# Bounding the number of routing-list scatter DMAs in flight on the Pool queue, with two alternating completion semaphores

A Trainium2 kernel in raw Bass, reviewed for correctness before it was run.

## The reference

~~~python
import numpy as np
import jax
import jax.numpy as jnp
def _softmax(x, axis=-1):
    return jax.nn.softmax(x, axis=axis)
def _gelu(x):
    return jax.nn.gelu(x, approximate=True)
def _silu(x):
    return jax.nn.silu(x)
def _sigmoid(x):
    return jax.nn.sigmoid(x)
def _layernorm(x, axis=-1, eps=1e-05):
    m = jnp.mean(x, axis=axis, keepdims=True)
    v = jnp.var(x, axis=axis, keepdims=True)
    return (x - m) / jnp.sqrt(v + eps)
def _scatter_add(tgt, idx, src, axis=0):
    return tgt.at[idx].add(src)
def _segment_sum(src, seg, n):
    return jax.ops.segment_sum(src, seg, n)
kernel_name = 'mk_xattn_ffn_d2_seqx_r2_1b20c8'
def setup_inputs(seed: int=0):
    np.random.seed(seed)
    _w = jnp.asarray
    def _rec_inputs():
        import jax
        import jax.numpy as jnp
        _rk = jax.random.key(seed)
        x = -0.0003929 + 0.9999 * jax.random.normal(jax.random.fold_in(_rk, 1), (8, 512, 512), jnp.float32)
        _lenS = 512 - jax.random.randint(jax.random.fold_in(_rk, 7), (8,), 0, max(1, 512 // 4) + 1, jnp.int32)
        _lenS2 = 120 - jax.random.randint(jax.random.fold_in(_rk, 8), (8,), 0, max(1, 120 // 4) + 1, jnp.int32)
        _ctx_1024P = jax.random.normal(jax.random.fold_in(_rk, 11), (8, 16, 512), jnp.float32)
        _ctx_1024c = jax.random.dirichlet(jax.random.fold_in(_rk, 511), 0.3 * jnp.ones((16,), jnp.float32), (8, 120))
        _ctx_1024t = jnp.einsum('bsk,bkd->bsd', _ctx_1024c, _ctx_1024P)
        _ctx_1024t = _ctx_1024t * jax.lax.rsqrt(jnp.mean(jnp.square(_ctx_1024t)) + 1e-12) * 0.953939
        ctx_1024 = 2.81802e-05 + 1.00001 * (_ctx_1024t + 0.3 * jax.random.normal(jax.random.fold_in(_rk, 611), (8, 120, 512), jnp.float32))
        return (x, ctx_1024)
    x, ctx_1024 = _rec_inputs()
    def _L0_xattn_setup():
        import jax, jax.numpy as jnp
        import numpy as np
        EMBED = 512
        B, I, J = (8, 1024, 1024)
        SCALE = EMBED ** (-0.5)
        key = jax.random.key(seed)
        ks = jax.random.split(key, 5)
        s = EMBED ** (-0.5)
        return {'q_in': jax.random.normal(ks[0], (B, I, EMBED), dtype=jnp.float32), 'k_v': jax.random.normal(ks[1], (B, J, EMBED), dtype=jnp.float32), 'Wq': jax.random.normal(ks[2], (EMBED, EMBED), dtype=jnp.float32) * s, 'bq': jnp.zeros((EMBED,), dtype=jnp.float32), 'Wk': jax.random.normal(ks[3], (EMBED, EMBED), dtype=jnp.float32) * s, 'bk': jnp.zeros((EMBED,), dtype=jnp.float32), 'Wv': jax.random.normal(ks[4], (EMBED, EMBED), dtype=jnp.float32) * s, 'bv': jnp.zeros((EMBED,), dtype=jnp.float32)}
    _L0_xattn_all = _L0_xattn_setup()
    _L0_xattn_in = {k: v for k, v in _L0_xattn_all.items() if k in ('Wq', 'bq', 'Wk', 'bk', 'Wv', 'bv')}
    del _L0_xattn_all
    def _L0_ffn_setup():
        import jax, jax.numpy as jnp
        import numpy as np
        INT8_MAX = 127.0
        def _absmax_scale(x, axes):
            amax = jnp.max(jnp.abs(x), axis=axes, keepdims=True)
            return jnp.maximum(amax, 1e-12) / INT8_MAX
        key = jax.random.key(seed)
        k1, k2 = jax.random.split(key)
        lhs = jax.random.normal(k1, (4, 4096, 512), dtype=jnp.float32)
        rhs = jax.random.normal(k2, (512, 512), dtype=jnp.float32)
        return {'lhs': lhs, 'rhs': rhs}
    _L0_ffn_all = _L0_ffn_setup()
    _L0_ffn_in = {k: v for k, v in _L0_ffn_all.items() if k in ('rhs',)}
    del _L0_ffn_all
    def _L1_xattn_setup():
        import jax, jax.numpy as jnp
        import numpy as np
        D_MODEL = 512
        N_HEADS = 16
        HEAD_DIM = D_MODEL // N_HEADS
        key = jax.random.key(seed)
        k1, k2, k3, k4, k5, k6 = jax.random.split(key, 6)
        B, T_q, T_kv = (4, 512, 2048)
        s = 1.0 / np.sqrt(D_MODEL)
        return {'query': jax.random.normal(k1, (B, T_q, D_MODEL), dtype=jnp.float32), 'kv_source': jax.random.normal(k2, (B, T_kv, D_MODEL), dtype=jnp.float32), 'w_q': jax.random.normal(k3, (D_MODEL, D_MODEL), dtype=jnp.float32) * s, 'w_k': jax.random.normal(k4, (D_MODEL, D_MODEL), dtype=jnp.float32) * s, 'w_v': jax.random.normal(k5, (D_MODEL, D_MODEL), dtype=jnp.float32) * s, 'w_o': jax.random.normal(k6, (D_MODEL, D_MODEL), dtype=jnp.float32) * s}
    _L1_xattn_all = _L1_xattn_setup()
    _L1_xattn_in = {k: v for k, v in _L1_xattn_all.items() if k in ('w_q', 'w_k', 'w_v', 'w_o')}
    del _L1_xattn_all
    def _L1_ffn_setup():
        import jax, jax.numpy as jnp
        import numpy as np
        B, S, H = (2, 1024, 512)
        E_DYN, E_FIX = (8, 1)
        I_DYN, I_FIX = (256, 1024)
        TOP_K = 4
        TOP_P = 0.75
        JITTER_EPS = 0.1
        CAPACITY_FACTOR = 1.25
        MIN_CAPACITY = 4
        def _sparse_mixer(scores):
            T = scores.shape[0]
            rows = jnp.arange(T)
            masked_scores = scores
            mults, sels = ([], [])
            for _ in range(TOP_K):
                thr = jnp.max(masked_scores, axis=-1, keepdims=True)
                sel = jnp.argmax(masked_scores, axis=-1)
                factor = jnp.maximum(jnp.abs(scores), jnp.abs(thr))
                jmask = (thr - scores) / factor > 2.0 * JITTER_EPS
                gates = jax.nn.softmax(jnp.where(jmask, -jnp.inf, masked_scores), axis=-1)
                mult = jnp.take_along_axis(gates, sel[:, None], axis=-1)[:, 0]
                masked_scores = masked_scores.at[rows, sel].set(-jnp.inf)
                mults.append(mult)
                sels.append(sel)
            return (jnp.stack(mults, axis=-1), jnp.stack(sels, axis=-1))
        key = jax.random.key(seed)
        k = jax.random.split(key, 8)
        sc = 0.02
        return {'hidden_states': jax.random.normal(k[0], (B, S, H), jnp.float32), 'gate_w': jax.random.normal(k[1], (E_DYN + E_FIX, H), jnp.float32) * sc, 'dyn_gate_w': jax.random.normal(k[2], (E_DYN, I_DYN, H), jnp.float32) * sc, 'dyn_up_w': jax.random.normal(k[3], (E_DYN, I_DYN, H), jnp.float32) * sc, 'dyn_down_w': jax.random.normal(k[4], (E_DYN, H, I_DYN), jnp.float32) * sc, 'sh_gate_w': jax.random.normal(k[5], (E_FIX, I_FIX, H), jnp.float32) * sc, 'sh_up_w': jax.random.normal(k[6], (E_FIX, I_FIX, H), jnp.float32) * sc, 'sh_down_w': jax.random.normal(k[7], (E_FIX, H, I_FIX), jnp.float32) * sc}
    _L1_ffn_all = _L1_ffn_setup()
    _L1_ffn_in = {k: v for k, v in _L1_ffn_all.items() if k in ('gate_w', 'dyn_gate_w', 'dyn_up_w', 'dyn_down_w', 'sh_gate_w', 'sh_up_w', 'sh_down_w')}
    del _L1_ffn_all
    return {'x': x, 'ctx_1024': ctx_1024, 'L0_xattn_Wq': _L0_xattn_in['Wq'], 'L0_xattn_bq': _L0_xattn_in['bq'], 'L0_xattn_Wk': _L0_xattn_in['Wk'], 'L0_xattn_bk': _L0_xattn_in['bk'], 'L0_xattn_Wv': _L0_xattn_in['Wv'], 'L0_xattn_bv': _L0_xattn_in['bv'], 'L0_ffn_rhs': _L0_ffn_in['rhs'], 'L1_xattn_w_q': _L1_xattn_in['w_q'], 'L1_xattn_w_k': _L1_xattn_in['w_k'], 'L1_xattn_w_v': _L1_xattn_in['w_v'], 'L1_xattn_w_o': _L1_xattn_in['w_o'], 'L1_ffn_gate_w': _L1_ffn_in['gate_w'], 'L1_ffn_dyn_gate_w': _L1_ffn_in['dyn_gate_w'], 'L1_ffn_dyn_up_w': _L1_ffn_in['dyn_up_w'], 'L1_ffn_dyn_down_w': _L1_ffn_in['dyn_down_w'], 'L1_ffn_sh_gate_w': _L1_ffn_in['sh_gate_w'], 'L1_ffn_sh_up_w': _L1_ffn_in['sh_up_w'], 'L1_ffn_sh_down_w': _L1_ffn_in['sh_down_w']}
def reference(x, ctx_1024, L0_xattn_Wq, L0_xattn_bq, L0_xattn_Wk, L0_xattn_bk, L0_xattn_Wv, L0_xattn_bv, L0_ffn_rhs, L1_xattn_w_q, L1_xattn_w_k, L1_xattn_w_v, L1_xattn_w_o, L1_ffn_gate_w, L1_ffn_dyn_gate_w, L1_ffn_dyn_up_w, L1_ffn_dyn_down_w, L1_ffn_sh_gate_w, L1_ffn_sh_up_w, L1_ffn_sh_down_w):
    import jax
    import jax.numpy as jnp
    def _L0_xattn_ref(q_in, k_v, Wq, bq, Wk, bk, Wv, bv):
        import jax, jax.numpy as jnp
        import numpy as np
        EMBED = 512
        B, I, J = (8, 1024, 1024)
        SCALE = EMBED ** (-0.5)
        q = q_in @ Wq + bq
        k = k_v @ Wk + bk
        v = k_v @ Wv + bv
        sim = jnp.einsum('bid,bjd->bij', q, k) * SCALE
        attn = jax.nn.softmax(sim, axis=-1)
        out = jnp.einsum('bij,bjd->bid', attn, v)
        return out
    def _L0_ffn_ref(lhs, rhs):
        import jax, jax.numpy as jnp
        import numpy as np
        INT8_MAX = 127.0
        def _absmax_scale(x, axes):
            amax = jnp.max(jnp.abs(x), axis=axes, keepdims=True)
            return jnp.maximum(amax, 1e-12) / INT8_MAX
        lhs_scale = _absmax_scale(lhs, (2,))
        rhs_scale = _absmax_scale(rhs, (0,))
        q_lhs = jnp.clip(jnp.round(lhs / lhs_scale), -INT8_MAX, INT8_MAX).astype(jnp.int8)
        q_rhs = jnp.clip(jnp.round(rhs / rhs_scale), -INT8_MAX, INT8_MAX).astype(jnp.int8)
        acc = jax.lax.dot_general(q_lhs, q_rhs, (((2,), (0,)), ((), ())), preferred_element_type=jnp.int32)
        return acc.astype(jnp.float32) * lhs_scale * rhs_scale
    def _L1_xattn_ref(query, kv_source, w_q, w_k, w_v, w_o):
        import jax, jax.numpy as jnp
        import numpy as np
        D_MODEL = 512
        N_HEADS = 16
        HEAD_DIM = D_MODEL // N_HEADS
        B, T_q, _ = query.shape
        T_kv = kv_source.shape[1]
        q = (query @ w_q.T).reshape(B, T_q, N_HEADS, HEAD_DIM)
        k = (kv_source @ w_k.T).reshape(B, T_kv, N_HEADS, HEAD_DIM)
        v = (kv_source @ w_v.T).reshape(B, T_kv, N_HEADS, HEAD_DIM)
        scale = HEAD_DIM ** (-0.5)
        attn = jax.nn.softmax(jnp.einsum('bqhd,bkhd->bhqk', q, k) * scale, axis=-1)
        out = jnp.einsum('bhqk,bkhd->bqhd', attn, v).reshape(B, T_q, D_MODEL)
        return out @ w_o.T
    def _L1_ffn_ref(hidden_states, gate_w, dyn_gate_w, dyn_up_w, dyn_down_w, sh_gate_w, sh_up_w, sh_down_w):
        import jax, jax.numpy as jnp
        import numpy as np
        B, S, H = (2, 1024, 512)
        E_DYN, E_FIX = (8, 1)
        I_DYN, I_FIX = (256, 1024)
        TOP_K = 4
        TOP_P = 0.75
        JITTER_EPS = 0.1
        CAPACITY_FACTOR = 1.25
        MIN_CAPACITY = 4
        def _sparse_mixer(scores):
            T = scores.shape[0]
            rows = jnp.arange(T)
            masked_scores = scores
            mults, sels = ([], [])
            for _ in range(TOP_K):
                thr = jnp.max(masked_scores, axis=-1, keepdims=True)
                sel = jnp.argmax(masked_scores, axis=-1)
                factor = jnp.maximum(jnp.abs(scores), jnp.abs(thr))
                jmask = (thr - scores) / factor > 2.0 * JITTER_EPS
                gates = jax.nn.softmax(jnp.where(jmask, -jnp.inf, masked_scores), axis=-1)
                mult = jnp.take_along_axis(gates, sel[:, None], axis=-1)[:, 0]
                masked_scores = masked_scores.at[rows, sel].set(-jnp.inf)
                mults.append(mult)
                sels.append(sel)
            return (jnp.stack(mults, axis=-1), jnp.stack(sels, axis=-1))
        Bv, Sv, Hv = hidden_states.shape
        T = Bv * Sv
        x = hidden_states.reshape(T, Hv)
        full_logits = x @ gate_w.T
        dyn_logits = full_logits[:, :E_DYN]
        probs = jax.nn.softmax(dyn_logits, axis=-1)
        sorted_p = jnp.sort(probs, axis=-1)[:, ::-1]
        csum = jnp.cumsum(sorted_p, axis=-1)
        dyn_k = jnp.minimum(jnp.sum(csum < TOP_P, axis=-1) + 1, TOP_K)
        mult, sel = _sparse_mixer(dyn_logits)
        slot_valid = jnp.arange(TOP_K)[None, :] < dyn_k[:, None]
        mult = jnp.where(slot_valid, mult, 0.0)
        rows = jnp.arange(T)
        rw = jnp.zeros((T, E_DYN), x.dtype).at[rows[:, None], sel].add(mult)
        rw = rw / jnp.sum(rw, axis=-1, keepdims=True)
        mask_dyn = (rw > 0).astype(jnp.int32)
        cap = max(int(np.ceil(T / E_DYN * CAPACITY_FACTOR)), MIN_CAPACITY)
        mask_dyn = mask_dyn * (jnp.cumsum(mask_dyn, axis=0) <= cap)
        expert_mask = jnp.concatenate([mask_dyn, jnp.ones((T, E_FIX), jnp.int32)], axis=-1)
        maskf = expert_mask.astype(x.dtype)
        gw = jax.nn.softmax(jnp.where(expert_mask == 0, -jnp.inf, full_logits), axis=-1)
        gd = rw * jnp.sum(gw[:, :E_DYN], axis=-1, keepdims=True)
        global_w = jnp.concatenate([gd, gw[:, E_DYN:]], axis=-1) * maskf
        g = jnp.einsum('th,eih->tei', x, dyn_gate_w)
        u = jnp.einsum('th,eih->tei', x, dyn_up_w)
        y_dyn = jnp.einsum('tei,ehi->teh', jax.nn.silu(g) * u, dyn_down_w)
        out = jnp.einsum('te,teh->th', global_w[:, :E_DYN], y_dyn)
        gs = jnp.einsum('th,fih->tfi', x, sh_gate_w)
        us = jnp.einsum('th,fih->tfi', x, sh_up_w)
        y_sh = jnp.einsum('tfi,fhi->tfh', jax.nn.silu(gs) * us, sh_down_w)
        out = out + jnp.einsum('tf,tfh->th', global_w[:, E_DYN:], y_sh)
        return out.reshape(Bv, Sv, Hv)
    x = x + _L0_xattn_ref(_layernorm(x, axis=-1), ctx_1024, L0_xattn_Wq, L0_xattn_bq, L0_xattn_Wk, L0_xattn_bk, L0_xattn_Wv, L0_xattn_bv)
    x = x + _L0_ffn_ref(_layernorm(x, axis=-1), L0_ffn_rhs)
    x = x + _L1_xattn_ref(_layernorm(x, axis=-1), ctx_1024, L1_xattn_w_q, L1_xattn_w_k, L1_xattn_w_v, L1_xattn_w_o)
    x = x + _L1_ffn_ref(_layernorm(x, axis=-1), L1_ffn_gate_w, L1_ffn_dyn_gate_w, L1_ffn_dyn_up_w, L1_ffn_dyn_down_w, L1_ffn_sh_gate_w, L1_ffn_sh_up_w, L1_ffn_sh_down_w)
    return x
_drawn_inputs = setup_inputs
def setup_inputs(seed=0):
    import zlib
    import numpy as np
    out = dict(_drawn_inputs(seed))
    spreads = {'L0_xattn_bq': (0.0, 0.336), 'L0_xattn_bk': (0.0, 0.8), 'L0_xattn_bv': (0.0, 0.1)}
    factors = {'L1_xattn_w_q': 6.261,
     'L1_xattn_w_k': 6.255,
     'L1_ffn_gate_w': 8.0,
     'L1_ffn_dyn_gate_w': 8.0,
     'L1_ffn_dyn_up_w': 8.0,
     'L1_ffn_dyn_down_w': 8.0,
     'L1_ffn_sh_gate_w': 8.0,
     'L1_ffn_sh_up_w': 8.0,
     'L1_ffn_sh_down_w': 8.0}
    for name, (base, spread) in spreads.items():
        noise = np.random.default_rng([zlib.crc32(name.encode()), seed]).standard_normal(out[name].shape)
        drawn = base * np.exp(spread * noise) if base else spread * noise
        out[name] = jnp.asarray(drawn.astype(out[name].dtype))
    for name, factor in factors.items():
        out[name] = (out[name] * factor).astype(out[name].dtype)
    return out
~~~

## The kernel before

This version passed the check below.

Parts that the change does not touch are left out, as marked.

~~~python
import concourse.bass as bass
from concourse import mybir
from contextlib import ExitStack
f32 = mybir.dt.float32
f16 = mybir.dt.float16
bf16 = mybir.dt.bfloat16
u32 = mybir.dt.uint32
ALU = mybir.AluOpType
ACT = mybir.ActivationFunctionType
AX = mybir.AxisListType
P = 128
B, S, D = 8, 512, 512
J = 120
T = B * S
NT = T // P
TB = S // P
KC = D // P
JB = B * J
HEADS, DH = 16, 32
HC = P // DH
E = 8
IE, IS = 256, 1024
CAP = 640
EPS = 1e-5
WS = 64.0
HS = 1.0 / 16
CT = CAP // P
WN = 2 * KC * IE + IE // P * D
PARTS = [slice(n * WN // 3, (n + 1) * WN // 3) for n in range(3)]
SC0 = float(D) ** -0.5
SC1 = float(DH) ** -0.5
PASSES = ((0, 0), (1, 0), (0, 1))
COPIES = 3
ROUND = 1.5 * 2.0 ** 23
# ... lines 35 to 43 left out
class Scope:
# ... lines 45 to 47 left out
    def sb(self, name, shape, dt=f32):
        return self.ctx.enter_context(self.nc.sbuf_tensor(self.stage + name, shape, dt))
    def ps(self, name, shape, dt=f32):
        return self.ctx.enter_context(self.nc.psum_tensor(self.stage + name, shape, dt))
    def sem(self, name):
        handle = self.nc.alloc_semaphore(self.stage + name)
# ... lines 54 to 103 left out
def front(nc, g, io):
    LEAD, LAG = 8, 7
    NH = JB // 2
    KN = HC * KC * J
    with ExitStack() as ctx:
# ... lines 109 to 181 left out
        j_mm, j_f, j_hi, j_lo = (m.sem(n) for n in ("j_mm", "j_f", "j_hi", "j_lo"))
        id0, ones_done, consts, rounds = m.sem("id0"), m.sem("ones_done"), m.sem("consts"), m.sem("rounds")
        r_s1, r_s2, r_q, r_dg, r_mm, r_out, r_bc, r_b = (
            m.sem(n) for n in ("r_s1", "r_s2", "r_q", "r_dg", "r_mm", "r_out", "r_bc", "r_b"))
# ... lines 186 to 193 left out
        NJ = len(jobs)
        REAL = ("v0", "m0", "k1", "v1")
        FIRST = -2
        def job_at(t):
            n = t - FIRST
            return n if 0 <= n < NJ else None
        def counted(kinds, n):
            return sum(kind in kinds for kind, _ in jobs[:n + 1])
        def last_of(kind, part):
            return max(n for n, (k, ix) in enumerate(jobs) if k == kind and (ix if isinstance(ix, int) else ix[1]) == part)
        def upto(kind, part):
            return counted(REAL, last_of(kind, part))
        def m0_parts(mm, h):
            return tuple(g.m0[:, part, mm, h * NH:(h + 1) * NH] for part in range(2))
# ... lines 208 to 218 left out
        SPLITS = ["L0_Wv", "L1_wvT", "L1_wkT", "L1_wqT", "L1_woT"]
# ... lines 220 to 224 left out
        with nc.Block() as block:
# ... lines 226 to 268 left out
            def _(pool):
                pool.memset(g.ident[:, :], 0.0).then_inc(id0, 1)
                pool.memset(ones, 1.0).then_inc(ones_done, 1)
                pool.memset(eps4[:, :], EPS).then_inc(consts, 1)
                pool.memset(half4[:, :], -0.5).then_inc(consts, 1)
                pool.memset(gain4[:, :], SC0 / WS).then_inc(consts, 1)
                pool.memset(g.half[:, :], -0.5).then_inc(consts, 1)
                pool.memset(g.eps[:, :], EPS).then_inc(consts, 1)
                pool.memset(g.one[:, :], 1.0).then_inc(consts, 1)
                pool.memset(g.ws[:, :], WS).then_inc(consts, 1)
                pool.wait_ge(id0, 1)
                pool.affine_select(out=g.ident[:, :], in_=g.ident[:, :], compare_op=ALU.not_equal, fill=1.0,
                                   base=0, pattern=[[-1, P]], channel_multiplier=1).then_inc(id0, 1)
                pool.wait_ge(consts, 7)
                def gains(k):
                    rows = slice(TB * (k % 2), TB * (k % 2) + TB)
# ... lines 285 to 323 left out
            def _(act):
# ... lines 325 to 361 left out
                def job_high(n):
# ... lines 363 to 365 left out
                    if kind == "v0":
                        act.wait_ge(j_f, counted(("v0",), n))
                        act.activation(hi, fstage[rows, n % 2, cols], ACT.Copy).then_inc(j_hi, 1)
                    elif kind == "m0":
                        act.wait_ge(j_mm, counted(REAL, n))
                        act.activation(hi, ps_j[rows, cols], ACT.Identity, bias=wcol[:, 1, ix[0]:ix[0] + 1]).then_inc(j_hi, 1)
                    else:
                        act.wait_ge(j_mm, counted(REAL, n))
                        act.activation(hi, ps_j[rows, cols], ACT.Copy, scale=1 / WS).then_inc(j_hi, 1)
                def rows_high(u):
# ... lines 376 to 451 left out
            def _(dve):
# ... lines 453 to 513 left out
                def job_first(n):
# ... lines 515 to 517 left out
                    if kind == "v0":
                        rows, cols = shape(kind)
                        dve.wait_ge(j_mm, counted(REAL, n))
                        if ix == 0:
                            dve.wait_ge(ctx_lo, 2)
                        dve.scalar_tensor_tensor(fstage[rows, n % 2, cols], ps_j[rows, cols], 1 / WS, bvb[rows, :], ALU.mult,
                                                 ALU.add).then_inc(j_f, 1)
                def job_low(n):
                    kind, ix = jobs[n]
                    rows, cols = shape(kind)
                    hi, lo = job_parts(kind, ix)
                    dve.wait_ge(j_hi, counted(REAL, n))
                    if kind == "v0":
                        dve.tensor_tensor(lo, fstage[rows, n % 2, cols], hi, ALU.subtract).then_inc(j_lo, 1)
# ... lines 532 to 671 left out
            def _(pe):
# ... lines 673 to 718 left out
                def job(n, half):
# ... lines 720 to 724 left out
                    if half == 0:
                        before = jobs[n - 1][0] if n else None
                        if before == "v0":
                            pe.wait_ge(j_f, counted(("v0",), n - 1))
                        elif before == "b":
                            pe.wait_ge(b_ok, 2)
                        elif before:
                            pe.wait_ge(j_lo, counted(REAL, n - 1))
                        if kind == "b":
                            bias_scores(1)
# ... lines 735 to 843 left out
def attention1(nc, g, io):
    LEAD, LAG = 6, 5
    PLACE = (1, 0, 2, 3)
# ... lines 847 to 1056 left out
                        return
                    act.wait_ge(c4["p_mm"], KC * u + c + 1)
                    need(act, c4["o_mm"], KC * (u - 1) + PLACE[c] + 1)
                    act.activation(pT[0:J, c, 0], ps_p[c % 2][0:J], ACT.Copy).then_inc(c4["p_hi"], 1)
                def exps(u, c):
                    if not live(u):
                        return
                    act.wait_ge(c4["max"], KC * u + c + 1)
                    need(act, s["inv"], u - 1)
                    need(act, c4["p_mm"], KC * (u - 1) + c + 1)
                    for h in range(HC):
                        n = c * HC + h
                        last = act.activation(prob[:, c, h, :], ps_s[c % 2][:, h, :], ACT.Exp, bias=nmax[:, u % 2, c, h:h + 1],
                                              accum_out=rsum[:, u % 2, n:n + 1])
                    last.then_inc(c4["exp"], 1)
                def query_high(u):
                    if live(u):
                        act.wait_ge(s["q_mm"], u + 1)
                        need(act, q_out[(u - 1) % 2], 16 * ((u - 1) // 2 + 1))
                        act.activation(qT[:, 0], ps_q[:, :, :], ACT.Copy, scale=SC1 / WS).then_inc(s["q_hi"], 1)
                def rows_high(u):
                    if live(u):
                        act.wait_ge(s["xt_mm"], u + 1)
                        need(act, s["q_mm"], u - 1)
                        act.activation(xT[:, u % 2, 0], ps_x[:, :, :], ACT.Copy).then_inc(s["xt_hi"], 1)
                def output_high(u):
                    if live(u):
                        act.wait_ge(s["o_tr"], u + 1)
                        need(act, s["y_mm"], u - 1)
                        act.activation(oT[:, u % 2, 0], ps_x[:, :, :], ACT.Copy).then_inc(s["o_hi"], 1)
                def gate_high(u):
                    if live(u):
                        act.wait_ge(s["g_tr"], u + 1)
                        need(act, s["l_mm"], u - 1)
                        need(act, gt_out[u % 2], 16 * (u // 2))
                        act.activation(gT[:, u % 2, 0], ps_g[:, :, :], ACT.Copy).then_inc(s["g_hi"], 1)
                def step(t):
                    prob_high(t - 1, 0)
                    query_high(t + 1)
                    rows_high(t + 2)
                    prob_high(t - 1, 1)
                    exps(t - 1, 3)
                    prob_high(t - 1, 2)
                    exps(t, 0)
                    exps(t, 1)
                    prob_high(t - 1, 3)
                    output_high(t - 2)
                    gate_high(t - 4)
                    exps(t, 2)
                    if t == NT + 1:
                        for n in range(2):
                            act.wait_ge(g.keys_in[n], 16 * COPIES * B // 2)
                        tokens(act, g, io, 0, 0, xs_in)
                    if t == 1:
                        act.wait_ge(gw_in, 16)
                        act.activation(gws[:, 0], gwf[:, :, :], ACT.Copy, scale=WS).then_inc(gw_hi, 1)
                steps(step)
                act.wait_ge(xs_in, 16 * TB)
            @block.tensor
            def _(pe):
                def scores(u, c):
                    if not live(u):
                        return
                    b = u // TB
                    if c == 0:
                        pe.wait_ge(q_in[u % 2], 16 * COPIES * (u // 2 + 1))
                    if c == 0 and u % TB == 0:
                        pe.wait_ge(g.keys_in[b % 2], 16 * COPIES * (b // 2 + 1))
                    need(pe, c4["exp"], KC * u + c - 1)
                    for h in range(HC):
                        last = pe.matmul(ps_s[c % 2][:, h, :], g.queries[0:3 * DH, u % 2, h, c * P:(c + 1) * P],
                                         g.keys[0:3 * DH, b % 2, h, c * J:(c + 1) * J], start=True, stop=True)
                    last.then_inc(c4["s_mm"], 1)
                def prob_transposed(u, c):
                    if not live(u):
                        return
                    pe.wait_ge(c4["exp"], KC * u + c + 1)
                    need(pe, c4["p_lo"], KC * u + c - 1)
                    for h in range(HC):
                        last = pe.transpose(ps_p[c % 2][0:J, h, :], prob[:, c, h, :], g.ident[:, :])
                    last.then_inc(c4["p_mm"], 1)
                def outputs(u, c):
                    if not live(u):
                        return
                    if c == PLACE.index(0):
                        need(pe, s["of"], u)
                    pe.wait_ge(c4["p_lo"], KC * u + c + 1)
                    for h in range(HC):
                        cols = slice((c * HC + h) * DH, (c * HC + h + 1) * DH)
                        for n, (a, b) in enumerate(((0, 0), (0, 1), (1, 0))):
                            last = pe.matmul(ps_o[:, cols], pT[0:J, c, a, h, :], g.v1[0:J, b, u // TB, cols],
                                             start=n == 0, stop=n == 2)
                    last.then_inc(c4["o_mm"], 1)
                def transposed(to, src):
                    for k in range(KC):
                        last = pe.transpose(to[:, k, :], src[:, k * P:(k + 1) * P], g.ident[:, :])
                    return last
                def rows_transposed(u):
                    if live(u):
                        pe.wait_ge(ln.ok, u + 1)
                        need(pe, s["xt_lo"], u)
                        need(pe, s["o_lo"], u - 4)
                        transposed(ps_x, ln.xn[:, u % 2]).then_inc(s["xt_mm"], 1)
                def queries(u, half):
                    if not live(u):
                        return
                    if half == 0:
                        pe.wait_ge(s["xt_lo"], u + 1)
                        need(pe, s["q_lo"], u)
                    for mm in (2 * half, 2 * half + 1):
                        last = matmuls(pe, ps_q[:, mm, :], lambda a, k: g.wq1[:, a, k, mm * P:(mm + 1) * P],
                                       lambda a, k: xT[:, u % 2, a, k, :])
                    if half == 1:
                        last.then_inc(s["q_mm"], 1)
                def output_transposed(u):
                    if live(u):
                        pe.wait_ge(s["of"], u + 1)
                        need(pe, s["o_lo"], u)
                        need(pe, s["xt_lo"], min(u + 5, NT))
                        need(pe, s["l_ok"], u - 2)
                        transposed(ps_x, of).then_inc(s["o_tr"], 1)
                def product(u, half):
                    if not live(u):
                        return
                    if half == 0:
                        pe.wait_ge(s["o_lo"], u + 1)
                        need(pe, s["x_new"], u)
                        need(pe, s["g_lo"], u - 1)
                    for k in (2 * half, 2 * half + 1):
                        for n, (a, b) in enumerate(PASSES):
                            last = pe.matmul(ps_y[:, :], oT[:, u % 2, a, k, :], g.wo1[:, b, k, :],
                                             start=k == 0 and n == 0, stop=k == KC - 1 and n == 2)
                    if half == 1:
                        last.then_inc(s["y_mm"], 1)
                def gate_transposed(u):
                    if live(u):
                        pe.wait_ge(lg.ok, u + 1)
                        need(pe, s["x_new"], min(u + 2, NT))
                        need(pe, s["g_lo"], u)
                        transposed(ps_g, lg.xn[:, u % 2]).then_inc(s["g_tr"], 1)
                def gate_logits(u):
                    if live(u):
                        pe.wait_ge(s["g_lo"], u + 1)
                        need(pe, s["xt_lo"], min(u + 8, NT))
                        need(pe, s["o_lo"], min(u + 3, NT))
                        need(pe, s["l_ok"], u)
                        pe.wait_ge(gw_lo, 1)
                        matmuls(pe, ps_l, lambda a, k: gT[:, u % 2, a, k, :], lambda a, k: gws[:, a, k, :]).then_inc(s["l_mm"], 1)
                def step(t):
                    outputs(t - 2, 0)
                    outputs(t - 2, 2)
                    prob_transposed(t - 1, 0)
                    scores(t - 1, 3)
                    outputs(t - 2, 3)
                    rows_transposed(t + 2)
                    prob_transposed(t - 1, 1)
                    scores(t, 0)
                    product(t - 3, 0)
                    prob_transposed(t - 1, 2)
                    gate_logits(t - 5)
                    queries(t + 2, 0)
                    scores(t, 1)
                    product(t - 3, 1)
                    prob_transposed(t - 1, 3)
                    outputs(t - 1, 1)
                    output_transposed(t - 2)
                    scores(t, 2)
                    gate_transposed(t - 4)
                    queries(t + 2, 1)
                steps(step)
TOPK = 4
TOP_P = 0.75
JITTER2 = 0.2
BIG = 1e30
OFF = float(1 << 20)
class Route:
    def __init__(self, m, g):
        A = lambda name: m.sb(name, [P, NT, E])
        V = lambda name: m.sb(name, [P, NT, 1])
        sm, alive, absl, rev, eq, pr, diff, fac, ex, keep = (
            A(n) for n in ("sm", "alive", "absl", "rev", "eq", "pr", "diff", "fac", "ex", "keep"))
        oh = [A(f"oh{k}") for k in range(TOPK)]
        rw, sel, pos, kept, wgt, slot = (A(n) for n in ("rw", "sel", "pos", "kept", "wgt", "slot"))
        cum0, cum1 = sm, absl
        thr = [V(f"thr{k}") for k in range(TOPK)]
        mult = [V(f"mult{k}") for k in range(TOPK)]
        mx, athr, z, z8, csum, valid, rsum, sd, sk = (
            V(n) for n in ("mx", "athr", "z", "z8", "csum", "valid", "rsum", "sd", "sk"))
        pk = [V(f"pk{k}") for k in range(1, TOPK)]
        full = m.sb("full", [P, NT, E + 1])
        selb = m.sb("selb", [P, NT, E], bf16)
        tri = m.sb("tri", [P, P], bf16)
        one = m.sb("one", [P, P], bf16)
        erow = m.sb("erow", [P, NT, E], mybir.dt.int32)
        token = m.sb("token", [P, NT, 1], mybir.dt.int32)
        blank = m.sb("blank", [P, E * CAP // P, 2], mybir.dt.int32)
        load = m.sb("load", [P, NT, TOPK, 2], u32)
        index = m.sb("index", [P, NT, TOPK], u32)
        counts = m.sb("counts", [P, 2, NT, E])
        done = m.sem("done")
        consts, exp_in, exp_out, sel_ok, count_mm, counted, lists, blank_out, listed = (
            m.sem(n) for n in ("consts", "exp_in", "exp_out", "sel_ok", "count_mm", "counted", "lists", "blank_out", "listed"))
        wide = lambda v: v[:, :, 0:1].to_broadcast([P, NT, E])
        def constants(pool, io):
            pool.iota(erow[:, :, :], pattern=[[0, NT], [1, E]], base=0, channel_multiplier=0).then_inc(consts, 1)
            pool.iota(token[:, :, :], pattern=[[P, NT], [0, 1]], base=0, channel_multiplier=1).then_inc(consts, 1)
            pool.iota(blank[:, :, 0:1].rearrange("p (e n) c -> p e n c", e=E),
                      pattern=[[0, E], [P, CAP // P], [0, 1]], base=T, channel_multiplier=1).then_inc(consts, 1)
            pool.memset(blank[:, :, 1:2], 0).then_inc(consts, 1)
            pool.memset(one[:, :], 1.0).then_inc(consts, 1)
            pool.wait_ge(consts, 5)
            pool.affine_select(out=tri[:, :], in_=one[:, :], compare_op=ALU.is_ge, fill=0.0, base=0,
                               pattern=[[1, P]], channel_multiplier=-1).then_inc(consts, 1)
            pool.wait_ge(consts, 6)
            pool.dma_start(io["lists"].rearrange("(n p) c -> p n c", p=P), blank[:, :, :].bitcast(u32)).then_inc(blank_out, 16)
            pool.wait_ge(blank_out, 16)
        def scatter(pool, io):
            pool.wait_ge(lists, 1)
            for t in range(NT):
                for k in range(TOPK):
                    pool.indirect_dma_start(
                        out=io["lists"], out_offset=bass.IndirectOffsetOnAxis(ap=index[:, t, k:k + 1], axis=0),
                        in_=load[:, t, k, :], in_offset=None, bounds_check=E * CAP - 1, oob_is_err=False) \
                        .then_inc(listed, 16)
            pool.wait_ge(listed, 16 * NT * TOPK)
        def exponentials(act, unit):
            if unit % 2 == 1 and unit < 2 * TOPK:
                act.wait_ge(exp_in, unit // 2 + 1)
                act.activation(ex[:, :, :], diff[:, :, :], ACT.Exp, scale=-1.0).then_inc(exp_out, 1)
            if unit == 2 * TOPK:
                for k in range(1, TOPK):
                    act.wait_ge(exp_in, TOPK + k)
                    act.activation(pk[k - 1][:, :, :], pk[k - 1][:, :, :], ACT.Exp).then_inc(exp_out, 1)
            if unit == 2 * TOPK + 5:
                act.wait_ge(exp_in, 2 * TOPK)
                act.activation(full[:, :, :], full[:, :, :], ACT.Exp).then_inc(exp_out, 1)
        def count(pe, bank):
            pe.wait_ge(consts, 6)
            pe.wait_ge(sel_ok, 1)
            pe.matmul(bank[:, 0], tri[:, :], selb[:, :, :], start=True, stop=True)
            pe.matmul(bank[:, 1], one[:, :], selb[:, :, :], start=True, stop=True).then_inc(count_mm, 1)
        def counted_wait(pe):
            pe.wait_ge(counted, 1)
        def pieces(dve, bank):
            chained = [0]
            def link(ins):
                chained[0] += 1
                ins.then_inc(done, 1)
                dve.wait_ge(done, chained[0])
            lg = g.logits[:, :, 0:E]
            tt, ts, stt = dve.tensor_tensor, dve.tensor_scalar, dve.scalar_tensor_tensor
            reduce = dve.tensor_reduce
            dve.wait_ge(consts, 6)
            link(dve.memset(alive[:, :, :], 1.0))
            link(dve.tensor_copy(sm[:, :, :], lg))
            link(stt(absl[:, :, :], lg, -1.0, lg, ALU.mult, ALU.max))
            link(ts(rev[:, :, :], erow[:, :, :], -1.0, float(E), ALU.mult, ALU.add))
            for k in range(TOPK):
                link(reduce(thr[k][:, :, :], sm[:, :, :], AX.X, ALU.max))
                link(tt(eq[:, :, :], sm[:, :, :], wide(thr[k]), ALU.is_equal))
                link(tt(pr[:, :, :], eq[:, :, :], rev[:, :, :], ALU.mult))
                link(reduce(mx[:, :, :], pr[:, :, :], AX.X, ALU.max))
                link(tt(oh[k][:, :, :], pr[:, :, :], wide(mx), ALU.is_equal))
                link(tt(fac[:, :, :], wide(thr[k]), lg, ALU.subtract))
                link(stt(athr[:, :, :], thr[k][:, :, :], -1.0, thr[k][:, :, :], ALU.mult, ALU.max))
                link(tt(keep[:, :, :], absl[:, :, :], wide(athr), ALU.max))
                link(stt(keep[:, :, :], keep[:, :, :], JITTER2, fac[:, :, :], ALU.mult, ALU.is_ge))
                link(tt(keep[:, :, :], keep[:, :, :], alive[:, :, :], ALU.mult))
                ts(diff[:, :, :], fac[:, :, :], 0.0, None, ALU.max).then_inc(exp_in, 1)
                yield
                dve.wait_ge(exp_out, k + 1)
                if k == 0:
                    link(reduce(z8[:, :, :], ex[:, :, :], AX.X, ALU.add))
                link(tt(keep[:, :, :], keep[:, :, :], ex[:, :, :], ALU.mult))
                link(reduce(z[:, :, :], keep[:, :, :], AX.X, ALU.add))
                link(dve.reciprocal(mult[k][:, :, :], z[:, :, :]))
                link(tt(alive[:, :, :], alive[:, :, :], oh[k][:, :, :], ALU.subtract))
                link(stt(sm[:, :, :], oh[k][:, :, :], -BIG, sm[:, :, :], ALU.mult, ALU.add))
                if k < TOPK - 1:
                    yield
            for k in range(1, TOPK):
                tt(pk[k - 1][:, :, :], thr[k][:, :, :], thr[0][:, :, :], ALU.subtract).then_inc(exp_in, 1)
            yield
            link(dve.reciprocal(z8[:, :, :], z8[:, :, :]))
            link(dve.tensor_copy(csum[:, :, :], z8[:, :, :]))
            link(tt(rw[:, :, :], oh[0][:, :, :], wide(mult[0]), ALU.mult))
            link(dve.tensor_copy(rsum[:, :, :], mult[0][:, :, :]))
            link(dve.tensor_copy(sel[:, :, :], oh[0][:, :, :]))
            for k in range(1, TOPK):
                link(ts(valid[:, :, :], csum[:, :, :], TOP_P, None, ALU.is_lt))
                dve.wait_ge(exp_out, TOPK + k)
                link(tt(pk[k - 1][:, :, :], pk[k - 1][:, :, :], z8[:, :, :], ALU.mult))
                link(tt(csum[:, :, :], csum[:, :, :], pk[k - 1][:, :, :], ALU.add))
                link(tt(mult[k][:, :, :], mult[k][:, :, :], valid[:, :, :], ALU.mult))
                link(tt(rsum[:, :, :], rsum[:, :, :], mult[k][:, :, :], ALU.add))
                link(tt(eq[:, :, :], oh[k][:, :, :], wide(mult[k]), ALU.mult))
                link(tt(rw[:, :, :], rw[:, :, :], eq[:, :, :], ALU.add))
                link(tt(eq[:, :, :], oh[k][:, :, :], wide(valid), ALU.mult))
                link(tt(sel[:, :, :], sel[:, :, :], eq[:, :, :], ALU.add))
                if k < TOPK - 1:
                    yield
            dve.tensor_copy(selb[:, :, :], sel[:, :, :]).then_inc(sel_ok, 1)
            link(dve.reciprocal(rsum[:, :, :], rsum[:, :, :]))
            link(tt(rw[:, :, :], rw[:, :, :], wide(rsum), ALU.mult))
            yield
            dve.wait_ge(count_mm, 1)
            dve.tensor_copy(counts[:, :, :, :], bank).then_inc(counted, 1)
            dve.wait_ge(counted, 1)
            link(dve.tensor_copy(cum0[:, :, :], counts[:, 1, :, :]))
            a, b, n = cum0, cum1, 1
            while n < NT:
                link(dve.tensor_copy(b[:, 0:n, :], a[:, 0:n, :]))
                link(tt(b[:, n:NT, :], a[:, n:NT, :], a[:, 0:NT - n, :], ALU.add))
                a, b, n = b, a, 2 * n
            link(tt(pos[:, :, :], a[:, :, :], counts[:, 1, :, :], ALU.subtract))
            link(tt(pos[:, :, :], pos[:, :, :], counts[:, 0, :, :], ALU.add))
            link(stt(kept[:, :, :], pos[:, :, :], float(CAP), sel[:, :, :], ALU.is_le, ALU.mult))
            yield
            link(ts(eq[:, :, :], kept[:, :, :], BIG, -BIG, ALU.mult, ALU.add))
            link(tt(full[:, :, 0:E], lg, eq[:, :, :], ALU.add))
            link(dve.tensor_copy(full[:, :, E:E + 1], g.logits[:, :, E:E + 1]))
            link(reduce(mx[:, :, :], full[:, :, :], AX.X, ALU.max))
            tt(full[:, :, :], full[:, :, :], mx[:, :, 0:1].to_broadcast([P, NT, E + 1]), ALU.subtract).then_inc(exp_in, 1)
            yield
            dve.wait_ge(exp_out, 2 * TOPK)
            link(reduce(z[:, :, :], full[:, :, :], AX.X, ALU.add))
            link(reduce(sd[:, :, :], full[:, :, 0:E], AX.X, ALU.add))
            link(dve.reciprocal(z[:, :, :], z[:, :, :]))
            link(ts(z[:, :, :], z[:, :, :], 1 / (WS * HS), None, ALU.mult))
            link(tt(g.gsh[:, :, :], full[:, :, E:E + 1], z[:, :, :], ALU.mult))
            link(tt(sd[:, :, :], sd[:, :, :], z[:, :, :], ALU.mult))
            link(tt(wgt[:, :, :], rw[:, :, :], wide(sd), ALU.mult))
            link(tt(wgt[:, :, :], wgt[:, :, :], kept[:, :, :], ALU.mult))
            yield
            link(stt(slot[:, :, :], erow[:, :, :], float(CAP), pos[:, :, :], ALU.mult, ALU.add))
            link(ts(slot[:, :, :], slot[:, :, :], -1.0 - OFF, None, ALU.add))
            link(tt(slot[:, :, :], slot[:, :, :], kept[:, :, :], ALU.mult))
            for k in range(TOPK):
                if k == TOPK // 2:
                    yield
                link(tt(eq[:, :, :], oh[k][:, :, :], slot[:, :, :], ALU.mult))
                link(reduce(sk[:, :, :], eq[:, :, :], AX.X, ALU.add))
                link(ts(index[:, :, k:k + 1], sk[:, :, :], OFF, None, ALU.add))
                link(tt(eq[:, :, :], oh[k][:, :, :], wgt[:, :, :], ALU.mult))
                link(reduce(load[:, :, k, 1:2].bitcast(f32), eq[:, :, :], AX.X, ALU.add))
                link(dve.tensor_copy(load[:, :, k, 0:1], token[:, :, :]))
            dve.tensor_copy(sk[:, :, :], sk[:, :, :]).then_inc(lists, 1)
            yield
        self.constants, self.scatter, self.exponentials = constants, scatter, exponentials
        self.count, self.counted_wait, self.pieces = count, counted_wait, pieces
def expert_weights(sp, g, io, e, c):
    to, done = g.ex_raw[:, c], g.ex_w_in[c]
    sp.dma_start(to[:, 0:KC * IE].rearrange("p (k n) -> p k n", k=KC),
                 io["dyn_gT"][e, :, :].rearrange("(k p) n -> p k n", p=P)).then_inc(done, 16)
    sp.dma_start(to[:, KC * IE:2 * KC * IE].rearrange("p (k n) -> p k n", k=KC),
                 io["dyn_uT"][e, :, :].rearrange("(k p) n -> p k n", p=P)).then_inc(done, 16)
    sp.dma_start(to[:, 2 * KC * IE:WN].rearrange("p (k n) -> p k n", k=IE // P),
                 io["dyn_dT"][e, :, :].rearrange("(k p) n -> p k n", p=P)).then_inc(done, 16)
def gather_rows(pool, g, io, e):
    for n in range(CT):
        pool.indirect_dma_start(
            out=g.ex_rows[:, e % 2, n, :], out_offset=None, in_=io["xn_rows"],
            in_offset=bass.IndirectOffsetOnAxis(ap=g.ex_slots[:, e * CT + n, 0:1], axis=0)).then_inc(g.ex_x_in[e % 2], 16)
def shared(nc, g, io):
    NC = IS // P
    with ExitStack() as ctx:
        m = Scope(nc, ctx, "shared")
        xT = g.xs
        sg = m.sb("sg", [P, 2, S])
        hf = m.sb("hf", [P, 2, S])
        hid = m.sb("hid", [P, 2, 2, S], f16)
        res = g.res
        gsh = m.sb("gsh", [P, NT, 1])
        wd = m.sb("wd", [P, 2, NC, D], f16)
        wd_raw = m.sb("wd_raw", [P, NC, D])
        g.gsh = gsh
        ps_g = [m.ps(f"ps_g{i}", [P, S]) for i in range(2)]
        ps_u = [m.ps(f"ps_u{i}", [P, S]) for i in range(2)]
        ps_y = [m.ps(f"ps_y{i}", [P, D]) for i in range(TB)]
        s = {n: m.sem(n) for n in ("g_mm", "u_mm", "silu", "hf", "h_hi", "h_lo", "d_mm", "y_ok", "warm", "wd_hi", "wd_lo", "kept", "w0_hi", "w0_lo")}
        wd_in = [m.sem(f"wd_in{n}") for n in range(2)]
        x_in = [m.sem(f"x_in{n}") for n in range(2)]
        out_done, slots_in = g.out_done, m.sem("slots_in")
        routing = Route(m, g)
        bank = ps_u[0][:, :].rearrange("p (a t e) -> p a t e", a=2, e=E)
        BORROW = NC + 4
        kept = wd_raw[:, 0:TB]
        def ok(b):
            return not isinstance(b, int) or 0 <= b < B
        with nc.Block() as block:
            @block.sync
            def _(sp):
                def step(b, d):
                    if ok(b + 1) and not (isinstance(b, int) and b < 0):
                        c = (d + 1) % 2
                        need(sp, s["u_mm"], NC * b)
                        tokens(sp, g, io, b + 1, c, x_in[c])
                    if isinstance(b, int) and b == -1:
                        down_rows = io["sh_dT"].rearrange("(c p) n -> p c n", p=P)
                        for n in range(2):
                            cs = slice(n * NC // 2, (n + 1) * NC // 2)
                            sp.dma_start(wd_raw[:, cs], down_rows[:, cs]).then_inc(wd_in[n], 16)
                    if ok(b - 1):
                        for i in range(TB):
                            sp.wait_ge(s["y_ok"], TB * (b - 1) + i + 1)
                            sp.dma_start(io["out"][bass.ds(((b - 1) * TB + i) * P, P), :], res[:, i]).then_inc(out_done, 16)
                    if isinstance(b, int) and b == B - 2:
                        for e in range(2):
                            expert_weights(sp, g, io, e, e)
                pipeline(sp, step, 1, 1, B, 2)
            @block.gpsimd
            def _(pool):
                routing.constants(pool, io)
                routing.scatter(pool, io)
                pool.dma_start(g.ex_slots[:, :, :], io["lists"].rearrange("(n p) c -> p n c", p=P)).then_inc(slots_in, 16)
                pool.wait_ge(slots_in, 16)
                pool.wait_ge(s["y_ok"], NT - 2 * TB)
                for e in range(2):
                    gather_rows(pool, g, io, e)
            @block.scalar
            def _(act):
                act.activation(sg[:, 0, 0:1], g.half[:, 0:1], ACT.Silu).then_inc(s["warm"], 1)
                act.wait_ge(s["warm"], 1)
                def step(b, d):
                    for c in range(NC):
# ... lines 1482 to 1580 left out
def experts(nc, g, io):
    HN = CAP // 2
    NI = IE // P
    with ExitStack() as ctx:
# ... lines 1585 to 1598 left out
        UNITS = [(h, i) for h in range(2) for i in range(NI)]
# ... lines 1600 to 1761 left out
def program(nc, io, out):
    Scope.semaphores = []
    with ExitStack() as ctx:
# ... lines 1765 to 1784 left out
        io["xn_rows"] = nc.dram_tensor("xn_rows", [T + CAP, D], f32, kind="Internal").ap()
        io["xt_tiles"] = nc.dram_tensor("xt_tiles", [NT, P, 2 * KC * P], f16, kind="Internal").ap()
        io["q_rows"] = nc.dram_tensor("q_rows", [NT, P, 2, KC * P], f16, kind="Internal").ap()
        io["k_rows"] = nc.dram_tensor("k_rows", [B, P, 2, KC * J], f16, kind="Internal").ap()
        io["lists"] = nc.dram_tensor("lists", [E * CAP, 2], u32, kind="Internal").ap()
        with ExitStack() as actx:
# ... lines 1791 to 1795 left out
            KN, QN = HC * KC * J, HC * KC * P
# ... lines 1797 to 1834 left out
def kernel(**inputs):
# ... lines 1836 to 1840 left out
    io = {name: nc.dram_tensor("in_" + name, v.shape, mybir.dt.from_np(v.dtype), kind="ExternalInput").ap()
          for name, v in arrays.items()}
    out = nc.dram_tensor("out_rows", (T + CAP, D), f32, kind="ExternalOutput").ap()
# ... lines 1844 to 1847 left out
~~~

## The change

The router writes each token's id and weight into the per-expert lists in DRAM with 128 small indirect DMAs from the Pool queue. Previously all of them were issued back to back on one semaphore and awaited together. The new version alternates between two semaphores and holds each scatter until the earlier one on the same semaphore has completed. At most two scatters are then outstanding, which keeps the descriptor load on the software DMA ring small, and both semaphores are drained before the lists are read back.

~~~diff
--- before.py
+++ after.py
@@ -1253,10 +1253,11 @@
         load = m.sb("load", [P, NT, TOPK, 2], u32)
         index = m.sb("index", [P, NT, TOPK], u32)
         counts = m.sb("counts", [P, 2, NT, E])
         done = m.sem("done")
-        consts, exp_in, exp_out, sel_ok, count_mm, counted, lists, blank_out, listed = (
-            m.sem(n) for n in ("consts", "exp_in", "exp_out", "sel_ok", "count_mm", "counted", "lists", "blank_out", "listed"))
+        consts, exp_in, exp_out, sel_ok, count_mm, counted, lists, blank_out = (
+            m.sem(n) for n in ("consts", "exp_in", "exp_out", "sel_ok", "count_mm", "counted", "lists", "blank_out"))
+        listed = [m.sem(f"listed{n}") for n in range(2)]
         wide = lambda v: v[:, :, 0:1].to_broadcast([P, NT, E])
         def constants(pool, io):
             pool.iota(erow[:, :, :], pattern=[[0, NT], [1, E]], base=0, channel_multiplier=0).then_inc(consts, 1)
             pool.iota(token[:, :, :], pattern=[[P, NT], [0, 1]], base=0, channel_multiplier=1).then_inc(consts, 1)
@@ -1273,13 +1274,15 @@
         def scatter(pool, io):
             pool.wait_ge(lists, 1)
             for t in range(NT):
                 for k in range(TOPK):
+                    need(pool, listed[k % 2], 16 * ((t * TOPK + k) // 2))
                     pool.indirect_dma_start(
                         out=io["lists"], out_offset=bass.IndirectOffsetOnAxis(ap=index[:, t, k:k + 1], axis=0),
                         in_=load[:, t, k, :], in_offset=None, bounds_check=E * CAP - 1, oob_is_err=False) \
-                        .then_inc(listed, 16)
-            pool.wait_ge(listed, 16 * NT * TOPK)
+                        .then_inc(listed[k % 2], 16)
+            for n in range(2):
+                pool.wait_ge(listed[n], 16 * NT * TOPK // 2)
         def exponentials(act, unit):
             if unit % 2 == 1 and unit < 2 * TOPK:
                 act.wait_ge(exp_in, unit // 2 + 1)
                 act.activation(ex[:, :, :], diff[:, :, :], ACT.Exp, scale=-1.0).then_inc(exp_out, 1)
~~~

## The check

The check is the build for the chip, then a run in the instruction-level simulator with its race detector on. The run must end, and the outputs must be finite and agree with the reference within bounds. The ways it can end:

A. it passes
B. a data race: two accesses to the same memory (SBUF, PSUM or DRAM) that nothing orders, a PSUM bank conflict among them
C. a semaphore race: a wait that different increments can meet, or an increment or clear that is not ordered with a wait and can change what the wait sees
D. deadlock or hang: instructions wait on each other for ever, whether the build finds the cycle, the simulator stops, or the run times out
E. NaN or inf turns up in an output or on the way
F. wrong values: finite, but they differ from the reference by more than the check allows
G. a read of memory that was never written or still holds another tile's data, or an access out of bounds
H. the build refuses the kernel: no space, an operand or instruction that the hardware rules do not allow, or a check of the builder such as low-precision accumulation
I. the chip stops the program with an error

## The review, before the run

The edit touches one semaphore, now two, and the waits in `scatter`. Data, addresses and operands of the DMAs are unchanged.

**Semaphore counts.** Let n = `t * TOPK + k`, from 0 to 127. `TOPK` is 4, so `k % 2` equals n % 2, and even n uses `listed[0]` while odd n uses `listed[1]`. Before scatter n, exactly n // 2 scatters have been issued on its semaphore, each adding 16. The wait asks for `16 * ((t * TOPK + k) // 2)`, which is 16 times that number.
- n = 0 and 1 ask for 0.
- n = 2 asks for 16 on `listed[0]`, supplied by n = 0. n = 3 asks for 16 on `listed[1]`, supplied by n = 1.
- n = 127 asks for 1008 on `listed[1]`, supplied by 63 earlier scatters.
- The final waits ask for `16 * NT * TOPK // 2` = 1024 on each, and each semaphore receives 64 × 16 = 1024.

No wait asks for an increment that has not been issued, so Pool cannot block itself.

**Ambiguous increments.** The Trainium skill's page on DMA warns that two DMAs sharing a semaphore can fill an intermediate count between them. Here each semaphore has one DMA in flight at a time. The next one is issued only after the full count, so value 16·m can only mean that the first m have landed. The old form was sound because its only wait was for the total.

**Zero count.** `need(pool, ..., 0)` uses the same helper as `need(act, gt_out[u % 2], 16 * (u // 2))`, which also starts at zero. A wait for at least 0 is harmless even if emitted. The helper's body is not shown, but `shared` calls it without a local definition, so it is module-level and visible from `scatter`.

**Out-of-bounds rows.** Dropped slots carry an index of about `OFF` and are skipped under `oob_is_err=False`. Their completion increment must still arrive in full. The old wait for 2048 already depended on that and was met.

**DRAM `lists`.** The blank fill is ordered before the scatters by `pool.wait_ge(blank_out, 16)`. Scatter n and n+1 can still overlap, but all 128 could overlap before and the check passed, so the new order only adds edges. Kept slots are distinct across tokens and experts. The read into `g.ex_slots` follows both final waits in Pool program order.

**SBUF `index` and `load`.** VectorE writes them and signals through `lists`, and Pool waits with `pool.wait_ge(lists, 1)`. Nothing rewrites them afterwards, so longer-lived scatters read stable data.

**Progress of other engines.** Pool now spends longer in `scatter`. After it come the slot load, the wait on `y_ok` and the two `gather_rows` calls. In the code shown, nothing Pool waits for inside `scatter` depends on its later work. The other `shared` engines shown do not wait for `listed`.

**Names and space.** `listed` is a local of `Route.__init__`, is not exported, and is used only in `scatter`. The names `listed0` and `listed1` are new in this stage. The tuple unpacking has eight targets and eight names. No SBUF or PSUM allocation changes. The change costs one more semaphore; the skill's overview gives 256 per core, and the total over all stages cannot be counted from the excerpt. `m.sem` registers the handles the same way as the others, so any end-of-stage handling applies.

**Numerics.** No arithmetic changes.

The place that deserves the least trust is the semaphore budget, since `Scope.sem` and several stages are not fully shown. The counts in `scatter` all close.

A 93%, B 1%, C 2%, D 1%, E 0.5%, F 0.5%, G 0.5%, H 1%, I 0.5%

Forecast: A

## The result

The version passed the check. It also gave the right result on a Trainium2 chip.

## An earlier try

An earlier version of this change failed with a semaphore race:

~~~text
SemaphoreRace: Pool (I-15655) waits for semaphore $133 shared_listed >= 16, which can be met by Pool (I-15649) (incremented it to 16) and also by Pool (I-15652) (incremented it to 32): on hardware the wait may pass after either.
~~~

From that version to this one:

~~~diff
--- before.py
+++ after.py
@@ -1248,44 +1248,46 @@
         tri = m.sb("tri", [P, P], bf16)
         one = m.sb("one", [P, P], bf16)
         erow = m.sb("erow", [P, NT, E], mybir.dt.int32)
         token = m.sb("token", [P, NT, 1], mybir.dt.int32)
         blank = m.sb("blank", [P, E * CAP // P, 2], mybir.dt.int32)
         load = m.sb("load", [P, NT, TOPK, 2], u32)
         index = m.sb("index", [P, NT, TOPK], u32)
         counts = m.sb("counts", [P, 2, NT, E])
         done = m.sem("done")
-        consts, exp_in, exp_out, sel_ok, count_mm, counted, lists, blank_out, listed = (
-            m.sem(n) for n in ("consts", "exp_in", "exp_out", "sel_ok", "count_mm", "counted", "lists", "blank_out", "listed"))
+        consts, exp_in, exp_out, sel_ok, count_mm, counted, lists, blank_out = (
+            m.sem(n) for n in ("consts", "exp_in", "exp_out", "sel_ok", "count_mm", "counted", "lists", "blank_out"))
+        listed = [m.sem(f"listed{n}") for n in range(2)]
         wide = lambda v: v[:, :, 0:1].to_broadcast([P, NT, E])
         def constants(pool, io):
             pool.iota(erow[:, :, :], pattern=[[0, NT], [1, E]], base=0, channel_multiplier=0).then_inc(consts, 1)
             pool.iota(token[:, :, :], pattern=[[P, NT], [0, 1]], base=0, channel_multiplier=1).then_inc(consts, 1)
             pool.iota(blank[:, :, 0:1].rearrange("p (e n) c -> p e n c", e=E),
                       pattern=[[0, E], [P, CAP // P], [0, 1]], base=T, channel_multiplier=1).then_inc(consts, 1)
             pool.memset(blank[:, :, 1:2], 0).then_inc(consts, 1)
             pool.memset(one[:, :], 1.0).then_inc(consts, 1)
             pool.wait_ge(consts, 5)
             pool.affine_select(out=tri[:, :], in_=one[:, :], compare_op=ALU.is_ge, fill=0.0, base=0,
                                pattern=[[1, P]], channel_multiplier=-1).then_inc(consts, 1)
             pool.wait_ge(consts, 6)
             pool.dma_start(io["lists"].rearrange("(n p) c -> p n c", p=P), blank[:, :, :].bitcast(u32)).then_inc(blank_out, 16)
             pool.wait_ge(blank_out, 16)
         def scatter(pool, io):
             pool.wait_ge(lists, 1)
             for t in range(NT):
                 for k in range(TOPK):
-                    need(pool, listed, 16 * (t * TOPK + k - 1))
+                    need(pool, listed[k % 2], 16 * ((t * TOPK + k) // 2))
                     pool.indirect_dma_start(
                         out=io["lists"], out_offset=bass.IndirectOffsetOnAxis(ap=index[:, t, k:k + 1], axis=0),
                         in_=load[:, t, k, :], in_offset=None, bounds_check=E * CAP - 1, oob_is_err=False) \
-                        .then_inc(listed, 16)
-            pool.wait_ge(listed, 16 * NT * TOPK)
+                        .then_inc(listed[k % 2], 16)
+            for n in range(2):
+                pool.wait_ge(listed[n], 16 * NT * TOPK // 2)
         def exponentials(act, unit):
             if unit % 2 == 1 and unit < 2 * TOPK:
                 act.wait_ge(exp_in, unit // 2 + 1)
                 act.activation(ex[:, :, :], diff[:, :, :], ACT.Exp, scale=-1.0).then_inc(exp_out, 1)
             if unit == 2 * TOPK:
                 for k in range(1, TOPK):
                     act.wait_ge(exp_in, TOPK + k)
                     act.activation(pk[k - 1][:, :, :], pk[k - 1][:, :, :], ACT.Exp).then_inc(exp_out, 1)
             if unit == 2 * TOPK + 5:
~~~

## Which parts matter

Each of these was run through the same check:

- the change without its part at lines 1277 to 1277 (from `pool.indirect_dma_start(`) of the kernel before: passed the check

## Why

Apart from allocating two semaphores in place of one, the edit lives in `scatter`, on Pool, and touches only how 128 indirect DMAs signal and wait. With n = `t * TOPK + k`, `NT` is 32 and `TOPK` is 4, so n runs from 0 to 127.

**The intermediate wait.** The risky line is `need(pool, listed[k % 2], 16 * ((t * TOPK + k) // 2))`. Since `TOPK` is even, `k % 2` equals n % 2, so even n use `listed[0]` and odd n use `listed[1]`. Before scatter n, exactly n // 2 scatters have been issued on its semaphore, and the wait asks for all of them. Each semaphore therefore never has more than one scatter in flight when it is tested, and a given value has one meaning.

**The earlier try decides this point.** It kept one semaphore and waited with `need(pool, listed, 16 * (t * TOPK + k - 1))`. That threshold is 16 only at n = 2, when scatters 0 and 1 have both been issued and nothing orders their completions. The tool reported the wait for `shared_listed >= 16` as one that "can be met by" the increment to 16 "and also by" the increment to 32. The Trainium skill's DMA page gives the chip's reason: a DMA's 16 counts come from separate engines, so a later DMA's early counts can make up what an earlier one still lacks. Both versions aim at two outstanding scatters; counting them on two semaphores, each with its own threshold, is what removed the report.

**The final waits.** `pool.wait_ge(listed[n], 16 * NT * TOPK // 2)` asks for 1024, and each semaphore gets 64 increments of 16. This is the total, so no subset can meet it. The run without the insertion before `pool.indirect_dma_start(` (read as the `need` line) passed, with 64 scatters free to overlap on each semaphore. The per-trip wait is thus a limit on outstanding scatters. The final waits alone were enough to order the scatters before the read of `io["lists"]` into `g.ex_slots`.

**The data.** `pool.wait_ge(lists, 1)` orders VectorE's writes of `index` and `load` before the scatters. `pool.wait_ge(blank_out, 16)` orders the blank fill before them. Kept entries go to distinct slots, and dropped ones get an index near `OFF`, past `bounds_check`. The edit changes none of this.

**Slips that would break it (none was run).**
- Asking for one scatter fewer on each semaphore could leave two in flight at a test (from n = 4 on), which is the earlier fault again.
- Asking for one more would hang: at n = 0 the wait stands before the scatter that would supply the count, on the same Pool queue, so Pool would wait for its own later instruction.
- With `TOPK` = 3 and the same text, n = 2 and n = 3 would both use `listed[0]`. The wait at n = 3 would ask for 16 after scatters 0 and 2 had been issued there. The scatter at n = 2 itself waits for 16 on `listed[0]`, so this target is already met and the wait would let a second scatter go out behind an unfinished one. At n = 4 the wait would ask for 32 on `listed[1]`, where only scatter 1 had been issued, so Pool would hang.

**Not settled.** No run shows whether the limit is needed on the chip, or what it costs in time. The body of `need` is not printed; the earlier try's message shows that it emits a wait at 16, and the passing run shows that its zero threshold does no harm.

## On a chip

This version also gave the right result on a Trainium2 chip, so for this program the simulator's pass was borne out. Still open is whether the limit on outstanding scatters matters there: the Trainium skill's page on debugging hangs names too many descriptors for the Pool queue's SBUF carveout as a cause of hangs, and nothing shown says how the simulator treats that limit or how the unthrottled form runs on a chip.

## The review in hindsight

The forecast was right, and the step that decided it was the "Ambiguous increments" paragraph: "Here each semaphore has one DMA in flight at a time." It rested on the count just above it, that before scatter n exactly n // 2 scatters have been issued on its semaphore. The earlier try failed on precisely the property that this paragraph tests.

The review also stated that "The old form was sound because its only wait was for the total." The run without the per-trip wait agrees, since it kept only waits for totals and passed.

One weakness is the choice of the place that deserves the least trust. The review named the semaphore budget. The earlier try shows that the intermediate threshold in the `need` line was the delicate spot, because the same limit of two outstanding scatters on one semaphore is refused. The review relied on `TOPK` being 4 for `k % 2` to alternate and checked that, but it did not say that an odd `TOPK` would undo the pairing.

## What to carry to other kernels

When a change adds a wait for part of a stream of DMAs, count how many DMAs are outstanding on that semaphore at each test. While more than one is outstanding, a threshold below the total issued can be met by a later DMA's increments if that DMA was issued without a wait for the counted ones; check whether the wait is for everything issued on that semaphore, whether each in-flight slot has its own semaphore and is awaited in full before it is used again, or whether the later DMAs are issued only after a wait for the full count of the earlier ones. A wait for the full total is not ambiguous however many overlap, but it does not order the overlapping DMAs against each other or limit the descriptors on the queue. Check also that the index that picks the semaphore really alternates in issue order.
